# A change to a kernel

A Trainium2 kernel in raw Bass. Each change is traced through the code before it is run; then its result is given, and at the end why.

## The inputs

From the reference program:

~~~python
kernel_name = 'mk_recurrent_d1_jaxref_r4_177763'
_drawn_inputs = setup_inputs
def setup_inputs(seed: int=0):
    np.random.seed(seed)
    _w = jnp.asarray
    def _L0_attn_setup():
        import jax, jax.numpy as jnp
        import numpy as np
        D_INNER = 512
        D_STATE = 16
        DT_RANK = 128
        BATCH = 2
        SEQLEN = 512
        key = jax.random.key(seed)
        ks = jax.random.split(key, 5)
        x = jax.random.normal(ks[0], (BATCH, SEQLEN, D_INNER), dtype=jnp.float32)
        x_proj_w = jax.random.normal(ks[1], (DT_RANK + 2 * D_STATE, D_INNER), dtype=jnp.float32) * (1.0 / np.sqrt(D_INNER))
        dt_proj_w = jax.random.normal(ks[2], (D_INNER, DT_RANK), dtype=jnp.float32) * (1.0 / np.sqrt(DT_RANK))
        dt_proj_b = jax.random.normal(ks[3], (D_INNER,), dtype=jnp.float32) * 0.1
        a_init = jnp.broadcast_to(jnp.arange(1, D_STATE + 1, dtype=jnp.float32)[None, :], (D_INNER, D_STATE))
        A_log = jnp.log(a_init)
        D_param = jnp.ones((D_INNER,), dtype=jnp.float32)
        return {'x': x, 'x_proj_w': x_proj_w, 'dt_proj_w': dt_proj_w, 'dt_proj_b': dt_proj_b, 'A_log': A_log, 'D_param': D_param}
    _L0_attn_in = _L0_attn_setup()
    def _L0_ffn_setup():
        import jax, jax.numpy as jnp
        import numpy as np
        N, S, D = (8, 512, 512)
        O = 512
        E = 8
        K = 2
        key = jax.random.key(seed)
        ks = jax.random.split(key, 5)
        scale_in = 1.0 / np.sqrt(D)
        x = jax.random.normal(ks[0], (N, S, D), dtype=jnp.float32)
        gate_w = jax.random.uniform(ks[1], (D, E), dtype=jnp.float32, minval=-scale_in, maxval=scale_in)
        gate_b = jax.random.uniform(ks[2], (E,), dtype=jnp.float32, minval=-scale_in, maxval=scale_in)
        expert_w = jax.random.uniform(ks[3], (E, D, O), dtype=jnp.float32, minval=-scale_in, maxval=scale_in)
        expert_b = jax.random.uniform(ks[4], (E, O), dtype=jnp.float32, minval=-scale_in, maxval=scale_in)
        return {'x': x, 'gate_w': gate_w, 'gate_b': gate_b, 'expert_w': expert_w, 'expert_b': expert_b}
    _L0_ffn_in = _L0_ffn_setup()
    _d = {'L0_attn_x': _L0_attn_in['x'], 'L0_attn_x_proj_w': _L0_attn_in['x_proj_w'], 'L0_attn_dt_proj_w': _L0_attn_in['dt_proj_w'], 'L0_attn_dt_proj_b': _L0_attn_in['dt_proj_b'], 'L0_attn_A_log': _L0_attn_in['A_log'], 'L0_attn_D_param': _L0_attn_in['D_param'], 'L0_ffn_gate_w': _L0_ffn_in['gate_w'], 'L0_ffn_gate_b': _L0_ffn_in['gate_b'], 'L0_ffn_expert_w': _L0_ffn_in['expert_w'], 'L0_ffn_expert_b': _L0_ffn_in['expert_b']}
    _x0 = _d['L0_attn_x']
    _d['L0_attn_x'] = jax.random.normal(jax.random.fold_in(jax.random.key(seed), 1), (16, 512, 512), dtype=_x0.dtype)
    del _x0
    return _d
def setup_inputs(seed=0):
    import zlib
    import numpy as np
    out = dict(_drawn_inputs(seed))
    spreads = {'L0_attn_D_param': (1.0, 0.2)}
    factors = {}
    for name, (base, spread) in spreads.items():
        noise = np.random.default_rng([zlib.crc32(name.encode()), seed]).standard_normal(out[name].shape)
        drawn = base * np.exp(spread * noise) if base else spread * noise
        out[name] = jnp.asarray(drawn.astype(out[name].dtype))
    for name, factor in factors.items():
        out[name] = (out[name] * factor).astype(out[name].dtype)
    return out
~~~

## The kernel

This version passes the check below. Parts that the changes do not touch are left out, as marked.

~~~python
from contextlib import ExitStack
import concourse.bass as bass
from concourse import mybir
ALU = mybir.AluOpType
ACT = mybir.ActivationFunctionType
AXIS = mybir.AxisListType
F32 = mybir.dt.float32
F32R = mybir.dt.float32r
U32 = mybir.dt.uint32
P = 128
LN_EPS = 1e-5
DA_BANKS = 3
AGAIN = 59
D_SLOTS = 4
DBX_PAIRS = 4
QUAD = 4
STEPS = {0: "Z1", 9: "Z2", 16: "NT0", 18: "NT1", 20: "NT2", 22: "NT3", 24: "NX0", 26: "NX1", 28: "Z3",
         35: "NK", 41: "NR", 42: "NS", 48: "NZ0"}
FIRST_STEPS = {0: "Z1", 9: "Z2", 21: "NT0", 23: "NT1", 25: "NT2", 27: "NT3", 29: "NX0", 31: "NX1", 33: "Z3",
               40: "NK", 45: "NR", 46: "NS", 50: "NZ0"}
LEAD_STEPS = ["NT0", "NT1", "NT2", "NT3", "NX0", "NX1", "NR", "NS", "NZ0", "NK"]
ORDER = list(STEPS.values())
COPY_LAG = 6
DELTA_LAG = 10
DVE_LAG = 7
FRONT = {"stats": (2, 3, 4, 5), "var": 5, "root": 8, "apply": (11, 13, 13, 15), "gate": 32, "rank": 38}
FIRST_FRONT = {"stats": (11, 11, 12, 12), "var": 13, "root": 16, "apply": (19, 19, 20, 20), "gate": 37, "rank": 44}
XD_AT = {62: 0, 7: 1, 31: 2, 46: 3}
XD_ADD_AT = 1
POOL_C = (2, 2, 1, 0)
TILES = 15
TILE_AT = {8 + (i * 36) // 10: i for i in range(TILES)}
FIRST_TILE_AT = {14 + (i * 34) // 10: i for i in range(TILES)}
LAST_TILE_AT = {5 + (i * 34) // 10: i for i in range(TILES)}
TURN_LEAD = 4
EVAC_LAG = 1
RELU_LAG = 7
LOAD_LAG = EVAC_LAG
STORE_LAG = RELU_LAG + 1
ROWS_AT = (61, 63)
COPY_Y_AT = {24: 0, 41: 1, 56: 2, 8: 3}
SIG_AT = ((27, 28, 29), (43, 44, 45), (57, 58, 59), (9, 11, 12))
LAST_SIG_AT = ((27, 28, 29), (43, 44, 45), (47, 48, 49), (51, 53, 54))
FIRST_AT = {3: (0, 1), 4: (2,), 6: (3,)}
SECOND_AT = {5: (0,), 6: (1,), 8: (2, 3)}
SCATTER_AT = {11: (0, 1, 2), 12: (3, 4, 5), 13: (6, 7)}
FIRST_SCATTER_AT = {12: (0, 1, 2), 13: (3, 4, 5), 14: (6, 7)}
def build(nc, x, xw, dw, db, alog, dpar, gw, gb, ew, eb, out):
    B, T, D = x.shape
    R = dw.shape[0]
    N = alog.shape[2]
    E = gw.shape[1]
    DT, TT = D // P, T // P
    UNITS = DT * N
    NQ = N // QUAD
    QUADS = DT * NQ
    NPAIR = N // 2
    PROJ = R + 2 * N + E
    BLK = 2 * TT
    WRING = 3
    CONST = 5 + TILES + E
    CONST_P = CONST + E + 4
    ND = [QUAD - POOL_C[q % NQ] for q in range(QUADS)]
    DVE_C = sum(ND)
    POOL_QUADS = [q for q in range(QUADS) if POOL_C[q % NQ]]
    PQ = len(POOL_QUADS) // DT
    ctx = ExitStack()
    with ctx:
        def sb(name, shape, dt=F32):
            return ctx.enter_context(nc.sbuf_tensor(name, shape, dt))
        def psum(name, shape):
            return ctx.enter_context(nc.psum_tensor(name, shape, F32))
        def sem(name):
            return ctx.enter_context(nc.semaphore(name))
        bc_dram = nc.dram_tensor("bc_rows", (B, 2 * N * T), F32, kind="Internal").ap()
        xs_dram = [nc.dram_tensor(f"xs_rows{i}", (TILES * P, D), F32, kind="Internal").ap() for i in range(2)]
        ys_dram = [nc.dram_tensor(f"ys_rows{i}", (TILES * P, D), F32, kind="Internal").ap() for i in range(2)]
        scan_ps = psum("scan_ps", [P, DA_BANKS, T])
        y_ps = psum("y_ps", [P, 2, TT, P])
        xt_ps = psum("xt_ps", [P, DT, P])
        z_ps = psum("z_ps", [P, D])
        proj_ps = psum("proj_ps", [P, T])
        ident = sb("ident", [P, P])
        tri = sb("tri", [P, P])
        ones = sb("ones", [P, E])
        seg = sb("seg", [P, E * BLK])
        thr = sb("thr", [P, E])
        iota = sb("iota", [P, TILES])
        pidx = sb("pidx", [P, 1])
        pick_f = sb("pick_f", [P, E])
# ... lines 91 to 98 left out
        xn = sb("xn", [P, TT, D])
        stats = sb("stats", [P, TT, 6])
        mv = sb("mv", [P, TT, 2])
        eps = sb("eps", [P, 1])
# ... lines 103 to 171 left out
        gate_step = sem("gate_step")
        hot_ready = sem("hot_ready")
        rank_step = sem("rank_step")
        tiles_min = sem("tiles_min")
        row_sum = sem("row_sum")
        place_hot = sem("place_hot")
        own_ready = sem("own_ready")
        place_sum = sem("place_sum")
        rows_ready = sem("rows_ready")
        tiles_ready = sem("tiles_ready")
        ehot_ready = sem("ehot_ready")
        da_ready = sem("da_ready")
        dbx_ready = sem("dbx_ready")
        scanned = sem("scanned")
        p_ready = sem("p_ready")
        p_used = sem("p_used")
        pp_ready = sem("pp_ready")
        pp_used = sem("pp_used")
        y_used = sem("y_used")
        xt_done = sem("xt_done")
        xst_ready = sem("xst_ready")
        z_done = sem("z_done")
        r_ready = sem("r_ready")
        sig_step = sem("sig_step")
        sig_ready = sem("sig_ready")
        out_step = sem("out_step")
        out_sum = sem("out_sum")
        def from_start(count):
            return max(count, 0) if isinstance(count, int) else count
        def is_last(b):
            return isinstance(b, int) and b == B - 1
        def is_first(b):
            return isinstance(b, int) and b == 0
        def is_second(b):
            return isinstance(b, int) and b == 1
        def step_no(b, name):
            if b is None:
                return LEAD_STEPS.index(name)
            order = [s for s in ORDER if s[0] != "N"] if is_last(b) else ORDER
            return b * len(ORDER) + (len(LEAD_STEPS) + order.index(name))
        def next_step(b, name):
            return step_no(None, name) if is_first(b) else step_no(b - 1, name)
        def steps_at(b):
            return FIRST_STEPS if is_first(b) else STEPS
        def front_at(b):
            return FIRST_FRONT if is_first(b) else FRONT
        def tiles_at(b):
            return FIRST_TILE_AT if is_first(b) else LAST_TILE_AT if is_last(b) else TILE_AT
        def tiles_before(b):
            return {} if is_first(b) else FIRST_TILE_AT if is_second(b) else TILE_AT
        def sig_at(b):
            return LAST_SIG_AT if is_last(b) else SIG_AT
        def delta_step(b, dt):
            return next_step(b, "NZ0") if dt == 0 else step_no(b, f"Z{dt}")
        def bank_of(j):
            return (j if j <= AGAIN else j - 1) % DA_BANKS
        def back(j):
            return next(i for i in range(1, UNITS) if bank_of((j - i) % UNITS) == bank_of(j))
        def on_dve(j):
            return j % QUAD < ND[j // QUAD]
        def dve_no(b, j):
            return b * DVE_C + (sum(ND[:j // QUAD]) + j % QUAD)
        def quad_no(b, q):
            return b * len(POOL_QUADS) + POOL_QUADS.index(q)
        def z_in_y(b, tt):
            return not is_last(b) and not (isinstance(b, int) and b == B - 2 and tt >= 2)
        def z_buf(b, tt):
            if is_last(b):
                return (proj_ps[:], xt_ps[:].rearrange("p c q -> p (c q)"), z_ps[:],
                        y_ps[:, 0].rearrange("p t q -> p (t q)"))[tt]
            if not z_in_y(b, tt):
                return proj_ps[:]
            return y_ps[:, tt % 2].rearrange("p t q -> p (t q)")
        def pair_no(b, k):
            return b * (UNITS // 2) + k
        def tile_no(b, i):
            return b * TILES + i
        def in_ring(pair, par, i):
            return pair * TILES + (par * TILES + i) // 2
        block = ctx.enter_context(nc.Block())
        def over_batches(body):
            for b in range(B):
                body(b, b % 2, b // 2)
        @block.sync
        def _(sp):
            def load_x(b):
                if b > 0:
                    sp.wait_ge(proj_done, next_step(b - 1, "NT3") + 1)
                    sp.wait_ge(sorted_st, b * BLK * 16)
                sp.dma_start(xn[:], x[b].rearrange("(t p) d -> p t d", p=P)).then_inc(x_in, 16)
            def zero_rows(i):
                for t in range(0, TILES, TT):
                    n = min(TT, TILES - t)
                    sp.dma_start(xs_dram[i][t * P:(t + n) * P, :].rearrange("(t p) d -> p t d", p=P),
                                 acc[:, 0:n, :]).then_inc(zero_st[i], 16)
            def send_bc(b):
                sp.wait_ge(proj_used, next_step(b, "NS") + 1)
                sp.dma_start(bc_dram[bass.ds(b, 1), :].rearrange("a (r t) -> (a r) t", t=T),
                             bc_row[:]).then_inc(bc_out, 16)
            def load_bc(b, dst, row, n, done):
                src = bc_dram[bass.ds(b, 1), row * T:(row + n) * T].rearrange("a f -> (a f)").partition_broadcast(P)
                sp.dma_start(dst.rearrange("p n t -> p (n t)"), src).then_inc(done, 16)
            def load_b(b, q):
                load_bc(b, b_sb[:, q * QUAD:(q + 1) * QUAD, :], q * QUAD, QUAD, b_in[q])
            def load_c(b, q):
                load_bc(b, c_sb[:, q * QUAD:q * QUAD + ND[q], :], N + q * QUAD, ND[q], c_in[q])
            def load_cp(b, q):
                load_bc(b, c_sb[:, q * QUAD + ND[q]:(q + 1) * QUAD, :], N + q * QUAD + ND[q], QUAD - ND[q], cp_in[q])
            def next_b(b, q):
                sp.wait_ge(dbx_ready, pair_no(b, 2 * (QUADS - NQ + q) + 1) + 1)
                load_b(b + 1, q)
            def next_c(b, q):
                sp.wait_ge(p_ready, dve_no(b, UNITS - N + q * QUAD + ND[q] - 1) + 1)
                load_c(b + 1, q)
            def next_cp(b, q):
                sp.wait_ge(pp_ready, quad_no(b, QUADS - NQ + q) + 1)
                load_cp(b + 1, q)
# ... lines 289 to 295 left out
            def load_xo(b, tt):
                sp.wait_ge(out_sum, from_start(b * TT + tt - 1))
                sp.dma_start(xo[:, tt % 2], x[b, tt * P:(tt + 1) * P, :]).then_inc(xo_in[tt % 2], 16)
            def store_out(b, tt):
                sp.wait_ge(out_sum, b * TT + tt + 1)
                sp.dma_start(out[b, tt * P:(tt + 1) * P, :], acc[:, tt]).then_inc(out_st[tt], 16)
            def load_first_rows(i):
                sp.wait_ge(sorted_st, BLK * 16)
                sp.dma_start(xs[:, i], xs_dram[0][i * P:(i + 1) * P, :]).then_inc(xs_in[i], 16)
# ... lines 305 to 387 left out
        def _(pool):
# ... lines 389 to 419 left out
            def times_c_quad(b, q):
                no = quad_no(b, q)
                if q < NQ:
                    pool.wait_ge(cp_in[q], (b + 1) * 16)
                pool.wait_ge(scanned, b * UNITS + (q + 1) * QUAD)
                pool.wait_ge(pp_used, from_start(no - 1))
                n, c, slot = (q % NQ) * QUAD + ND[q], QUAD - ND[q], POOL_QUADS.index(q) % 2
                nc.gpsimd.tensor_tensor(pp_sb[:, slot, 0:c], h_sb[:, slot, 0:c], c_sb[:, n:n + c, :],
                                        ALU.mult).then_inc(pp_ready, 1)
            def scatter(b, par, blks):
# ... lines 430 to 435 left out
                for blk in blks:
                    nc.gpsimd.indirect_dma_start(
                        xs_dram[par], bass.IndirectOffsetOnAxis(ap=row_u[:, par, blk:blk + 1], axis=0),
                        xn[:, blk % TT, :], None).then_inc(sorted_st, 16)
            def gather_first(b, par, pair, tts):
                if 0 in tts:
                    pool.wait_ge(ys_out[0], in_ring(pair, par, TILES + 1) * 16)
                    pool.wait_ge(ys_out[1], in_ring(pair, par, TILES) * 16)
                if is_first(b):
                    pool.wait_ge(zero_st[1], 4 * 16)
                for tt in tts:
# ... lines 447 to 452 left out
            def gather_second(b, par, tts):
# ... lines 454 to 456 left out
                for tt in tts:
                    nc.gpsimd.indirect_dma_start(
                        acc[:, tt, :], None, ys_dram[par],
                        bass.IndirectOffsetOnAxis(ap=row_u[:, par, TT + tt:TT + tt + 1], axis=0),
                        compute_op=ALU.add).then_inc(acc_in[tt], 16)
            def batch(b, par, pair):
                before = pair if par else pair - 1
                for j in range(QUADS):
                    dbx_pair(b, 2 * j)
                    dbx_pair(b, 2 * j + 1)
                    if is_first(b) and j == 1:
                        scatter(0, 0, range(BLK))
                    if j - 2 in POOL_QUADS:
                        times_c_quad(b, j - 2)
                    elif j - 2 + QUADS in POOL_QUADS and not is_first(b):
                        times_c_quad(b - 1, j - 2 + QUADS)
                    if not is_first(b):
                        if j in FIRST_AT:
                            gather_first(b - 1, 1 - par, before, FIRST_AT[j])
                        if j in SECOND_AT:
                            gather_second(b - 1, 1 - par, SECOND_AT[j])
                    at = FIRST_SCATTER_AT if is_first(b) else SCATTER_AT
                    if not is_last(b) and j in at:
                        scatter(b + 1, 1 - par, at[j])
                    if is_last(b) and j == QUADS - 1:
                        gather_first(b, par, pair, range(TT))
            over_batches(batch)
            for q in (QUADS - 2, QUADS - 1):
# ... lines 485 to 488 left out
        def _(act):
# ... lines 490 to 494 left out
            def ln_apply(b, tt):
                act.wait_ge(bn_done, (b + 1) * 6)
                nc.scalar.activation(xn[:, tt, :], xn[:, tt, :], ACT.Identity, scale=rstd[:, tt:tt + 1],
                                     bias=shift[:, tt:tt + 1]).then_inc(xn_ready, 1)
            def copy_t(b, par, dt, no):
# ... lines 500 to 503 left out
                nc.scalar.activation(xT[:, par, dt, :], proj_ps[:], ACT.Copy).then_inc(proj_used, 1)
            def copy_tok(b, pair, no):
                act.wait_ge(proj_done, no + 1)
                act.wait_ge(hot_ready, b)
                nc.scalar.activation(tok[:, 2 * pair:2 * pair + 2, :],
                                     proj_ps[:, 0:2 * PROJ].rearrange("p (t r) -> p t r", r=PROJ),
                                     ACT.Copy).then_inc(proj_used, 1)
            def copy_dun(no):
                act.wait_ge(proj_done, no + 1)
                nc.scalar.activation(dun[:], proj_ps[:], ACT.Copy).then_inc(proj_used, 1)
            def copy_bc(b, no):
                act.wait_ge(proj_done, no + 1)
                act.wait_ge(bc_out, b * 16)
                nc.scalar.activation(bc_row[:], proj_ps[0:2 * N, :], ACT.Copy).then_inc(proj_used, 1)
            def softplus(b, dt, no, part):
                k = b * DT + dt
                bias = db_sb[:, dt:dt + 1]
                exp_part = u_sb[:, dt % 2, :]
                if part == 0:
                    act.wait_ge(proj_done, no + 1)
                    act.wait_ge(dbx_ready, from_start((k - 1) * NPAIR))
                    nc.scalar.activation(exp_part, proj_ps[:], ACT.Abs, bias=bias).then_inc(sp_step, 1)
                    nc.scalar.activation(proj_ps[:], proj_ps[:], ACT.Relu, bias=bias).then_inc(sp_max, 1)
                if part == 1:
                    act.wait_ge(sp_step, k * 2 + 1)
                    nc.scalar.activation(exp_part, exp_part, ACT.Exp, scale=-1.0).then_inc(sp_step, 1)
                if part == 2:
                    act.wait_ge(sp_step, k * 2 + 2)
                    nc.scalar.activation(exp_part, exp_part, ACT.Ln, bias=1.0).then_inc(sp_ready, 1)
            def keep_delta(b, dt):
                act.wait_ge(u_ready, b * DT + dt + 1)
                nc.scalar.activation(delta[:, dt % 2, :], proj_ps[:], ACT.Copy).then_inc(proj_used, 1)
            def times_d(b, par, dt):
                act.wait_ge(proj_used, next_step(b, f"NT{dt}") + 1)
                act.wait_ge(xd_used, b * DT + dt)
                nc.scalar.activation(xD[:], xT[:, par, dt, :], ACT.Copy,
                                     scale=dpar_sb[:, dt:dt + 1]).then_inc(xd_ready, 1)
            def da_unit(b, j):
                dt, n = j // N, j % N
                u = b * UNITS + j
                if n == 0:
                    act.wait_ge(proj_used, delta_step(b, dt) + 1)
                r = back(j)
                before, of = (j - r, b) if j >= r else (j - r + UNITS, b - 1)
                if on_dve(before):
                    act.wait_ge(p_ready, from_start(dve_no(of, before) + 1))
                else:
                    act.wait_ge(scanned, from_start(u - r + 1))
                nc.scalar.activation(scan_ps[:, bank_of(j), :], delta[:, dt % 2, :], ACT.Exp,
                                     scale=a_sb[:, dt, n:n + 1]).then_inc(da_ready, 1)
            def copy_y(b, par, dt):
                k = b * DT + dt
                act.wait_ge(p_used, dve_no(b, dt * N + N - QUAD + ND[dt * NQ + NQ - 1] - 1) + 1)
                act.wait_ge(pp_used, (k + 1) * PQ)
                act.wait_ge(out_sum, from_start((b - 1) * TT))
                nc.scalar.activation(s_sb[:, par, :, dt * P:(dt + 1) * P], y_ps[:, dt % 2],
                                     ACT.Copy).then_inc(y_used, 1)
            def keep_turned(b, par, i):
                g = tile_no(b, i)
                act.wait_ge(xt_done, g + 1)
                act.wait_ge(z_done, from_start(g - 1))
                nc.scalar.activation(xsT[:, (par * TILES + i) % 2], xt_ps[:], ACT.Copy).then_inc(xst_ready, 1)
            def tile_relu(b, par, pair, i):
                slot = (par * TILES + i) % 2
                act.wait_ge(z_done, tile_no(b, i) + 1)
                act.wait_ge(ys_out[slot], in_ring(pair, par, i) * 16)
                nc.scalar.activation(r_sb[:, slot], z_ps[:], ACT.Relu, scale=0.5).then_inc(r_ready, 1)
            def load_rows(b, par, i):
                slot = (par * TILES + i) % 2
                act.wait_ge(xt_done, from_start(tile_no(b, i) - 1))
                if i < 2:
                    act.wait_ge(sorted_st, (b + 1) * BLK * 16)
                nc.scalar.dma_start(xs[:, slot], xs_dram[par][i * P:(i + 1) * P, :]).then_inc(xs_in[slot], 16)
            def store_rows(b, par, i):
                slot = (par * TILES + i) % 2
                act.wait_ge(r_ready, tile_no(b, i) + 1)
                if i == 0:
                    for tt in range(TT):
                        act.wait_ge(acc_in[tt], from_start((b - 1) * 32))
                nc.scalar.dma_start(ys_dram[par][i * P:(i + 1) * P, :], r_sb[:, slot]).then_inc(ys_out[slot], 16)
            def sigmoid(b, tt, part):
                c = b * TT * 2 + tt * 2
                z = z_buf(b, tt)
                if part == 0:
                    act.wait_ge(y_used, b * DT + DT if is_last(b) else b * DT + DT + 1 + (tt if z_in_y(b, tt) else 0))
                    act.wait_ge(acc_in[tt], (b + 1) * 32)
                    if not is_last(b) or tt == 0:
                        act.wait_ge(out_sum, from_start(b * TT + tt))
                    nc.scalar.activation(z, acc[:, tt], ACT.Exp, scale=-1.0).then_inc(sig_step, 1)
                if part == 1:
                    act.wait_ge(sig_step, c + 1)
                    nc.scalar.activation(z, z, ACT.Ln, bias=1.0).then_inc(sig_step, 1)
                if part == 2:
                    act.wait_ge(sig_step, c + 2)
                    nc.scalar.activation(z, z, ACT.Exp, scale=-1.0).then_inc(sig_ready, 1)
            act.add_instruction(mybir.InstLoadActFuncSet(
                name=nc.get_next_instruction_name(), act_func_set_id=6,
                engine=mybir.EngineType.Activation))
            act.wait_ge(eps_set, 1)
            ln_root(0)
            for tt in range(TT):
                ln_apply(0, tt)
            act.wait_ge(w_const, 9 * 16)
            nc.scalar.activation(a_sb[:], a_sb[:], ACT.Exp).then_inc(a_exp, 1)
            for dt in range(DT):
                copy_t(0, 0, dt, step_no(None, f"NT{dt}"))
            for pair in range(2):
                copy_tok(0, pair, step_no(None, f"NX{pair}"))
            copy_dun(step_no(None, "NR"))
            copy_bc(0, step_no(None, "NS"))
            for part in range(3):
                softplus(0, 0, step_no(None, "NZ0"), part)
            keep_delta(0, 0)
            times_d(0, 0, 0)
            act.wait_ge(a_ready, 1)
            def batch(b, par, pair):
                nxt = not is_last(b)
                steps, front, sig = steps_at(b), front_at(b), sig_at(b)
                tiles, before = tiles_at(b), tiles_before(b)
                for j in range(UNITS):
                    if j - LOAD_LAG in tiles and tiles[j - LOAD_LAG] + 2 < TILES:
                        load_rows(b, par, tiles[j - LOAD_LAG] + 2)
                    if j in ROWS_AT and nxt:
                        load_rows(b + 1, 1 - par, ROWS_AT.index(j))
                    if j - STORE_LAG in tiles:
                        store_rows(b, par, tiles[j - STORE_LAG])
                    if j - STORE_LAG + UNITS in before:
                        store_rows(b - 1, 1 - par, before[j - STORE_LAG + UNITS])
                    if j == front["root"] and nxt:
                        ln_root(b + 1)
                    for tt in range(TT):
                        if j == front["apply"][tt] and nxt:
                            ln_apply(b + 1, tt)
                    name = steps.get(j - COPY_LAG)
                    if name and (nxt or name[0] != "N"):
                        no = step_no(b, name)
                        if name[:2] == "NT":
                            copy_t(b + 1, 1 - par, int(name[2]), no)
                        elif name[:2] == "NX":
                            copy_tok(b + 1, int(name[2]), no)
                        elif name == "NR":
                            copy_dun(no)
                        elif name == "NS":
                            copy_bc(b + 1, no)
                    for part in range(3):
                        name = steps.get(j - COPY_LAG - part)
                        if name == "NZ0" and nxt:
                            softplus(b + 1, 0, step_no(b, name), part)
                        elif name and name[0] == "Z":
                            softplus(b, int(name[1]), step_no(b, name), part)
                    name = steps.get(j - DELTA_LAG)
                    if name == "NZ0" and nxt:
                        keep_delta(b + 1, 0)
                    elif name and name[0] == "Z":
                        keep_delta(b, int(name[1]))
                    if j in XD_AT and XD_AT[j] > 0:
                        times_d(b, par, XD_AT[j])
                    elif j in XD_AT and nxt:
                        times_d(b + 1, 1 - par, 0)
                    if j - EVAC_LAG in tiles:
                        keep_turned(b, par, tiles[j - EVAC_LAG])
                    if j - RELU_LAG in tiles:
                        tile_relu(b, par, pair, tiles[j - RELU_LAG])
                    if j - RELU_LAG + UNITS in before:
                        tile_relu(b - 1, 1 - par, pair if par else pair - 1, before[j - RELU_LAG + UNITS])
                    if j in COPY_Y_AT:
                        if COPY_Y_AT[j] < DT - 1:
                            copy_y(b, par, COPY_Y_AT[j])
                        elif not is_first(b):
                            copy_y(b - 1, 1 - par, DT - 1)
                    for part in range(3):
                        for tt in range(TT - 1):
                            if j == sig[tt][part] and not is_first(b):
                                sigmoid(b - 1, tt, part)
                        if j == SIG_AT[TT - 1][part] and not is_first(b) and not is_second(b):
                            sigmoid(b - 2, TT - 1, part)
                        if j == LAST_SIG_AT[TT - 1][part] and is_last(b):
                            sigmoid(b - 1, TT - 1, part)
                    da_unit(b, j)
            over_batches(batch)
            copy_y(B - 1, 1, DT - 1)
            for tt in range(TT):
                for part in range(3):
                    sigmoid(B - 1, tt, part)
        @block.vector
        def _(dve):
            def ln_stats(b, tt):
                dve.wait_ge(x_in, (b + 1) * 16)
                nc.vector.bn_stats(stats[:, tt, :], xn[:, tt, :]).then_inc(bn_done if tt == TT - 1 else bn_part, 1)
            def ln_var(b):
                dve.wait_ge(bn_part, (b + 1) * (TT - 1))
                dve.wait_ge(bn_done, b * 6 + 1)
                nc.vector.memset(pad[:], 0.0)
                for tt in range(TT):
                    last = nc.vector.bn_aggr(mv[:, tt, :], stats[:, tt, :])
                last.then_inc(bn_done, 1)
            def ln_newton(b):
                dve.wait_ge(ln_act, b * 2 + 2)
                c = b * 6 + 2
                for tt in range(TT):
                    last = nc.vector.tensor_scalar(newt[:, tt:tt + 1], mv[:, tt, 1:2], LN_EPS, rstd[:, tt:tt + 1],
                                                   ALU.add, ALU.mult)
                last.then_inc(bn_done, 1)
                dve.wait_ge(bn_done, c + 1)
                for tt in range(TT):
                    last = nc.vector.tensor_scalar(newt[:, tt:tt + 1], newt[:, tt:tt + 1], rstd[:, tt:tt + 1], -0.5,
                                                   ALU.mult, ALU.mult)
                last.then_inc(bn_done, 1)
                dve.wait_ge(bn_done, c + 2)
                for tt in range(TT):
                    last = nc.vector.tensor_scalar(rstd[:, tt:tt + 1], newt[:, tt:tt + 1], 1.5, rstd[:, tt:tt + 1],
                                                   ALU.add, ALU.mult)
                last.then_inc(bn_done, 1)
# ... lines 717 to 721 left out
            def delta_u(b, par, dt):
                k = b * DT + dt
                dve.wait_ge(sp_ready, k + 1)
                dve.wait_ge(sp_max, k + 1)
                nc.vector.tensor_tensor(proj_ps[:], proj_ps[:], u_sb[:, dt % 2, :], ALU.add).then_inc(d_sum, 1)
                dve.wait_ge(d_sum, k + 1)
                dve.wait_ge(proj_used, next_step(b, f"NT{dt}") + 1)
                nc.vector.tensor_tensor(u_sb[:, dt % 2, :], proj_ps[:], xT[:, par, dt, :],
                                        ALU.mult).then_inc(u_ready, 1)
            GATE_CHAIN = 3
            def gate(b):
                dve.wait_ge(proj_used, next_step(b, "NX1") + 1)
                c = b * GATE_CHAIN
                nc.vector.memset(pad[:], 0.0)
                for tt in range(TT):
                    last = nc.vector.max(top[:, tt, :], tok[:, tt, R + 2 * N:])
                last.then_inc(gate_step, 1)
                dve.wait_ge(gate_step, c + 1)
                nc.vector.memset(pad[:], 0.0)
                for tt in range(TT):
                    last = nc.vector.max_index(topi[:, tt, :], top[:, tt, :], tok[:, tt, R + 2 * N:])
                last.then_inc(gate_step, 1)
                dve.wait_ge(gate_step, c + 2)
                nc.vector.tensor_reduce(topf[:], topi[:, :, 0:2].unsqueeze(3), AXIS.X, ALU.max).then_inc(gate_step, 1)
                dve.wait_ge(gate_step, c + 3)
                for k in range(2):
                    for tt in range(TT):
                        last = nc.vector.tensor_scalar(hot[:, :, k * TT + tt], iota[:, 0:E + 1], topf[:, tt, k:k + 1], None,
                                                       ALU.is_equal)
                last.then_inc(hot_ready, 1)
            RANK_CHAIN = 9
            def rank(b, par):
                no = next_step(b, "NK")
                c = b * RANK_CHAIN
                within, total = proj_ps[:, 0:E * BLK], proj_ps[:, E * BLK:2 * E * BLK]
                incl, chosen = proj_ps[:, 2 * E * BLK:3 * E * BLK], proj_ps[:, 3 * E * BLK:4 * E * BLK]
                tiles_of, tiles_to = proj_ps[:, 4 * E * BLK:4 * E * BLK + E], proj_ps[:, 4 * E * BLK + E:4 * E * BLK + 2 * E]
                expert_of = proj_ps[:, 4 * E * BLK + 2 * E:4 * E * BLK + 2 * E + TILES]
                row_of = proj_ps[:, 4 * E * BLK + 4 * E:4 * E * BLK + 4 * E + BLK]
                flat = place[:].rearrange("p e k -> p (e k)")
                by_place = chosen.rearrange("p (e k) -> p e k", k=BLK)
                by_expert = incl.rearrange("p (e k) -> p e k", k=BLK)
                dve.wait_ge(proj_done, no + 1)
                nc.vector.tensor_tensor_scan(incl, seg[:], total, 0.0, ALU.mult, ALU.add).then_inc(rank_step, 1)
                dve.wait_ge(rank_step, c + 1)
                nc.vector.tensor_tensor(over[:], by_expert[:, :, BLK - 1].unsqueeze(2).to_broadcast([P, E, E]),
                                        thr[:].unsqueeze(1).to_broadcast([P, E, E]), ALU.is_gt).then_inc(rank_step, 1)
                dve.wait_ge(rank_step, c + 2)
                nc.vector.tensor_reduce(tiles_of, over[:], AXIS.X, ALU.add).then_inc(rank_step, 1)
                nc.vector.tensor_reduce(tiles_own[:], over[:], AXIS.X, ALU.add).then_inc(own_ready, 1)
                dve.wait_ge(rank_step, c + 3)
                nc.vector.tensor_tensor_scan(tiles_to, ones[:], tiles_of, 0.0, ALU.mult,
                                             ALU.add).then_inc(rank_step, 1)
                dve.wait_ge(rank_step, c + 4)
                dve.wait_ge(own_ready, b + 1)
                nc.vector.tensor_tensor(tiles_from[:], tiles_to, tiles_own[:], ALU.subtract).then_inc(rank_step, 1)
                nc.vector.tensor_tensor(upto[:], tiles_to.unsqueeze(1).to_broadcast([P, TILES, E]),
                                        iota[:].unsqueeze(2).to_broadcast([P, TILES, E]), ALU.is_le
                                        ).then_inc(rank_step, 1)
                dve.wait_ge(rank_step, c + 5)
                nc.vector.scalar_tensor_tensor(place[:], tiles_from[:].unsqueeze(2).to_broadcast([P, E, BLK]),
                                               float(P), by_expert, ALU.mult, ALU.add).then_inc(rank_step, 1)
                dve.wait_ge(rank_step, c + 7)
                nc.vector.tensor_tensor(flat, flat, total, ALU.subtract).then_inc(rank_step, 1)
                nc.vector.tensor_reduce(expert_of, upto[:], AXIS.X, ALU.add).then_inc(rank_step, 1)
                dve.wait_ge(rank_step, c + 8)
                nc.vector.tensor_tensor(chosen, flat, within, ALU.add).then_inc(place_sum, 1)
                dve.wait_ge(rank_step, c + 9)
                nc.vector.tensor_scalar(expert_of, expert_of, float(E - 1), None, ALU.min).then_inc(tiles_min, 1)
                dve.wait_ge(place_sum, b + 1)
                nc.vector.tensor_tensor(place[:], by_place, hot[:, 0:E, :], ALU.mult).then_inc(place_hot, 1)
                dve.wait_ge(tiles_min, b + 1)
                nc.vector.tensor_copy(expert_u[:, par, :], expert_of).then_inc(tiles_ready, 1)
                nc.vector.tensor_scalar(expert_hot[:, par, :], expert_of, pidx[:, 0:1], None,
                                        ALU.is_equal).then_inc(ehot_ready, 1)
                dve.wait_ge(place_hot, b + 1)
                nc.vector.tensor_reduce(row_of, place[:].rearrange("p e k -> p k e"), AXIS.X,
                                        ALU.add).then_inc(row_sum, 1)
                dve.wait_ge(row_sum, b + 1)
                for tt in range(TT):
                    dve.wait_ge(acc_in[tt], from_start((b - 1) * 32))
                nc.vector.tensor_copy(row_u[:, par, :], row_of).then_inc(rows_ready, 1)
                dve.wait_ge(rows_ready, b + 1)
                dve.wait_ge(ehot_ready, b + 1)
                nc.vector.memset(pad[:], 0.0).then_inc(proj_used, 1)
            def scan(b, j):
                u = b * UNITS + j
                q, r = j // QUAD, j % QUAD
                dve.wait_ge(da_ready, u + 1)
                if r % 2 == 0:
                    dve.wait_ge(dbx_ready, pair_no(b, j // 2) + 1)
                bank = scan_ps[:, bank_of(j), :]
                state = bank
                if not on_dve(j):
                    dve.wait_ge(pp_ready, from_start(quad_no(b, q) - 1))
                    state = h_sb[:, POOL_QUADS.index(q) % 2, r - ND[q], :]
                nc.vector.tensor_tensor_scan(state, bank, dbx[:, j // 2 % DBX_PAIRS, r % 2, :], 0.0,
                                             ALU.mult, ALU.add).then_inc(scanned, 1)
            def times_c(b, j):
                dt, n = j // N, j % N
                u = b * UNITS + j
                dve.wait_ge(scanned, u + 1)
                if dt == 0 and n % QUAD == 0:
                    dve.wait_ge(c_in[n // QUAD], (b + 1) * 16)
                dve.wait_ge(p_used, from_start(dve_no(b, j) - D_SLOTS + 1))
                nc.vector.tensor_tensor(p_sb[:, dve_no(0, j) % D_SLOTS, :], scan_ps[:, bank_of(j), :], c_sb[:, n, :],
                                        ALU.mult).then_inc(p_ready, 1)
            def combine(b, par, tt):
                c = b * TT * 2 + tt * 2
                z = z_buf(b, tt)
                dve.wait_ge(sig_ready, b * TT + tt + 1)
                dve.wait_ge(acc_in[tt], (b + 1) * 32)
                nc.vector.tensor_tensor(z, z, acc[:, tt], ALU.mult).then_inc(out_step, 1)
                dve.wait_ge(y_used, (b + 1) * DT)
                dve.wait_ge(out_step, c + 1)
                nc.vector.tensor_tensor(z, z, s_sb[:, par, tt], ALU.mult).then_inc(out_step, 1)
                dve.wait_ge(out_step, c + 2)
                dve.wait_ge(xo_in[tt % 2], (b * 2 + tt // 2 + 1) * 16)
                nc.vector.tensor_tensor(acc[:, tt], z, xo[:, tt % 2], ALU.add).then_inc(out_sum, 1)
            nc.vector.memset(acc[:], 0.0).then_inc(acc_zero, 1)
            nc.vector.memset(eps[:], LN_EPS).then_inc(eps_set, 1)
            for tt in range(TT):
                ln_stats(0, tt)
            ln_var(0)
            ln_newton(0)
            dve.wait_ge(a_exp, 1)
            nc.vector.tensor_scalar(a_sb[:], a_sb[:], -1.0, None, ALU.mult).then_inc(a_ready, 1)
            dve.wait_ge(const_p, CONST_P)
            nc.vector.scalar_tensor_tensor(pick_f[:], iota[:, 0:E], 1.0, pick_f[:], ALU.add, ALU.mult).then_inc(eb_step, 1)
            nc.vector.memset(eb_sb[:].bitcast(F32), 0.0).then_inc(eb_step, 1)
            dve.wait_ge(eb_step, 2)
            dve.wait_ge(w_const, 9 * 16)
            nc.vector.tensor_reduce(pidx[:], pick_f[:], AXIS.X, ALU.add).then_inc(eb_step, 1)
            for lo in (0, 32):
                nc.vector.tensor_copy(eb_sb[lo:lo + E, :], s_sb[lo:lo + E, 0, 0, :]).then_inc(eb_step, 1)
            dve.wait_ge(eb_step, 5)
            nc.vector.tensor_scalar(pidx[:], pidx[:], -1.0, None, ALU.add).then_inc(eb_step, 1)
            nc.vector.tensor_tensor(eb_sb[32:32 + E, :], s_sb[32:32 + E, 0, 0, :], eb_sb[32:32 + E, :].bitcast(F32),
                                    ALU.subtract).then_inc(eb_step, 1)
            gate(0)
            delta_u(0, 0, 0)
            dve.wait_ge(eb_step, 7)
            rank(0, 0)
            def batch(b, par, pair):
                nxt = not is_last(b)
                steps, front, sig = steps_at(b), front_at(b), sig_at(b)
                for j in range(UNITS):
                    scan(b, j)
                    if nxt:
                        for tt in range(TT):
                            if j == front["stats"][tt]:
                                ln_stats(b + 1, tt)
                        if j == front["var"]:
                            ln_var(b + 1)
                        if j == front["root"]:
                            ln_newton(b + 1)
                        if j == front["gate"]:
                            gate(b + 1)
                        if j == front["rank"]:
                            rank(b + 1, 1 - par)
                    name = steps.get(j - DVE_LAG)
                    if name and name[0] == "Z":
                        delta_u(b, par, int(name[1]))
                    if name == "NZ0" and nxt:
                        delta_u(b + 1, 1 - par, 0)
                    for tt in range(TT - 1):
                        if j == sig[tt][2] and not is_first(b):
                            combine(b - 1, 1 - par, tt)
                    if j == SIG_AT[TT - 1][2] and not is_first(b) and not is_second(b):
                        combine(b - 2, par, TT - 1)
                    if j == LAST_SIG_AT[TT - 1][2] and is_last(b):
                        combine(b - 1, 1 - par, TT - 1)
                    if j >= 1 and on_dve(j - 1):
                        times_c(b, j - 1)
                    if j == 0 and not is_first(b):
                        times_c(b - 1, UNITS - 1)
            over_batches(batch)
            times_c(B - 1, UNITS - 1)
            for tt in range(TT):
                combine(B - 1, 1, tt)
        @block.tensor
        def _(pe):
            def bank_free(no):
                pe.wait_ge(proj_used, no)
            def turn_x(b, dt, no):
                bank_free(no)
                if dt == 0:
                    pe.wait_ge(xn_ready, (b + 1) * TT)
                for tt in range(TT):
                    last = nc.tensor.matmul(proj_ps[:, tt * P:(tt + 1) * P], xn[:, tt, dt * P:(dt + 1) * P],
                                            ident[:], start=True, stop=True, is_transpose=True)
                last.then_inc(proj_done, 1)
            def x_proj_gate(par, half, no):
                bank_free(no)
                for tt in (2 * half, 2 * half + 1):
                    for c in range(DT):
                        last = nc.tensor.matmul(proj_ps[:, (tt % 2) * PROJ:(tt % 2 + 1) * PROJ],
                                                xT[:, par, c, tt * P:(tt + 1) * P], xwg_sb[:, c, :],
                                                start=(c == 0), stop=(c == DT - 1), skip_group_check=True)
                    last = nc.tensor.matmul(proj_ps[:, (tt % 2) * PROJ + R + 2 * N:(tt % 2 + 1) * PROJ],
                                            ones[0:1, 0:1].to_broadcast([1, P]), gb_sb[0:1, :],
                                            start=False, stop=True, skip_group_check=True)
                last.then_inc(proj_done, 1)
            def turn_tok(lo, hi, no):
                bank_free(no)
                for tt in range(TT):
                    last = nc.tensor.matmul(proj_ps[0:hi - lo, tt * P:(tt + 1) * P], tok[:, tt, lo:hi],
                                            ident[:], start=True, stop=True, is_transpose=True)
                last.then_inc(proj_done, 1)
# ... lines 931 to 937 left out
            def dt_proj(dt, no):
                bank_free(no)
                nc.tensor.matmul(proj_ps[:], dw_sb[:, dt * P:(dt + 1) * P], dun[:],
                                 start=True, stop=True).then_inc(proj_done, 1)
            def turn_rows(b, par, pair, i):
                g = tile_no(b, i)
                slot = (par * TILES + i) % 2
                pe.wait_ge(xs_in[slot], (in_ring(pair, par, i) + 1) * 16)
                pe.wait_ge(xst_ready, g)
                for c in range(DT):
# ... lines 948 to 950 left out
            def tile(b, par, i):
# ... lines 952 to 955 left out
                if i == 0:
                    pe.wait_ge(ehot_ready, b + 1)
                    if is_first(b):
                        pe.wait_ge(eb_step, 7)
                pe.wait_ge(r_ready, g)
# ... lines 961 to 996 left out
            def steps_for(name, b, par, no):
                if name[:2] == "NT":
                    turn_x(b, int(name[2]), no)
                elif name[:2] == "NX":
                    x_proj_gate(par, int(name[2]), no)
                elif name == "NR":
                    turn_tok(0, R, no)
                elif name == "NS":
                    turn_tok(R, R + 2 * N, no)
                elif name == "NK":
                    count_rows(b, no)
                elif name == "NZ0":
                    dt_proj(0, no)
            pe.wait_ge(const_p, CONST_P)
            for name in LEAD_STEPS:
                if name == "NX0":
                    pe.wait_ge(w_const, 9 * 16)
                steps_for(name, 0, 0, step_no(None, name))
            def batch(b, par, pair):
                steps, tiles = steps_at(b), tiles_at(b)
                for j in range(UNITS):
                    name = steps.get(j)
                    if name and name[0] == "N":
                        if not is_last(b):
                            steps_for(name, b + 1, 1 - par, step_no(b, name))
                    elif name:
                        dt_proj(int(name[1]), step_no(b, name))
                    if j + TURN_LEAD in tiles:
                        turn_rows(b, par, pair, tiles[j + TURN_LEAD])
                    if j in tiles:
                        tile(b, par, tiles[j])
                    if on_dve(j):
                        add_y(b, j)
                    if j % QUAD == 2:
                        q = j // QUAD - 2
                        if q in POOL_QUADS:
                            add_y_quad(b, q)
                        elif q + QUADS in POOL_QUADS and not is_first(b):
                            add_y_quad(b - 1, q + QUADS)
            over_batches(batch)
# ... lines 1037 to 1039 left out
_SHAPES = {"out": (16, 512, 512)}
def kernel(L0_attn_x, L0_attn_x_proj_w, L0_attn_dt_proj_w, L0_attn_dt_proj_b, L0_attn_A_log, L0_attn_D_param,
# ... lines 1042 to 1046 left out
    def lay(a):
        return np.ascontiguousarray(a)
    def by_tile(a):
        a = np.asarray(a)
        return lay(np.moveaxis(a.reshape(a.shape[0] // 128, 128, *a.shape[1:]), 0, 1))
# ... lines 1052 to 1064 left out
    args = [nc.dram_tensor(f"in_{n}", a.shape, mb.dt.from_np(a.dtype), kind="ExternalInput").ap()
            for n, a in arrays.items()]
    out = nc.dram_tensor("out", _SHAPES["out"], mb.dt.float32, kind="ExternalOutput").ap()
    build(nc, *args, out)
    r = run_bass_kernel_spmd(nc, [{f"in_{n}": a for n, a in arrays.items()}], core_ids=[0])
    return r.results[0]["out"]
~~~

## The check

Each version is built for the chip and then run in the instruction-level simulator with its race detector on. The run must end, and the outputs must be finite and agree with the reference within bounds. A version can fail by a data race, a semaphore race, a deadlock, NaN or inf, wrong values, a read of memory that it has not written, or a refusal by the build. The simulator fills memory that was never written with NaN and refuses most reads of bytes that still belong to an earlier tile.

## Change 1, to the kernel above

~~~diff
--- before.py
+++ after.py
@@ -14,32 +14,36 @@
 D_SLOTS = 4
 DBX_PAIRS = 4
 QUAD = 4
-STEPS = {0: "Z1", 9: "Z2", 16: "NT0", 18: "NT1", 20: "NT2", 22: "NT3", 24: "NX0", 26: "NX1", 28: "Z3",
-         35: "NK", 41: "NR", 42: "NS", 48: "NZ0"}
+STEPS = {0: "Z1", 9: "Z2", 16: "NT0", 18: "NT1", 20: "NT2", 22: "NT3", 24: "NX0", 27: "NX1", 30: "Z3",
+         38: "NK", 43: "NR", 45: "NS", 50: "NZ0"}
 FIRST_STEPS = {0: "Z1", 9: "Z2", 21: "NT0", 23: "NT1", 25: "NT2", 27: "NT3", 29: "NX0", 31: "NX1", 33: "Z3",
                40: "NK", 45: "NR", 46: "NS", 50: "NZ0"}
 LEAD_STEPS = ["NT0", "NT1", "NT2", "NT3", "NX0", "NX1", "NR", "NS", "NZ0", "NK"]
 ORDER = list(STEPS.values())
-COPY_LAG = 6
-DELTA_LAG = 10
-DVE_LAG = 7
-FRONT = {"stats": (2, 3, 4, 5), "var": 5, "root": 8, "apply": (11, 13, 13, 15), "gate": 32, "rank": 38}
+COPY_AT = {7: "Z1", 15: "Z2", 22: "NT0", 24: "NT1", 26: "NT2", 28: "NT3", 31: "NX0", 34: "NX1", 38: "Z3",
+           48: "NR", 50: "NS", 56: "NZ0"}
+FIRST_COPY_AT = {7: "Z1", 15: "Z2", 27: "NT0", 29: "NT1", 31: "NT2", 33: "NT3", 35: "NX0", 37: "NX1", 39: "Z3",
+                 51: "NR", 52: "NS", 56: "NZ0"}
+DELTA_AT = {11: "Z1", 20: "Z2", 42: "Z3", 60: "NZ0"}
+FIRST_DELTA_AT = {11: "Z1", 20: "Z2", 43: "Z3", 60: "NZ0"}
+FRONT = {"stats": (2, 3, 4, 5), "var": 5, "root": 8, "apply": (11, 14, 15, 16), "gate": 34, "rank": 41}
 FIRST_FRONT = {"stats": (11, 11, 12, 12), "var": 13, "root": 16, "apply": (19, 19, 20, 20), "gate": 37, "rank": 44}
-XD_AT = {62: 0, 7: 1, 31: 2, 46: 3}
+XD_AT = {62: 0, 6: 1, 31: 2, 47: 3}
 XD_ADD_AT = 1
 POOL_C = (2, 2, 1, 0)
 TILES = 15
-TILE_AT = {8 + (i * 36) // 10: i for i in range(TILES)}
+TILE_AT = {j: i for i, j in enumerate((6, 9, 12, 16, 20, 25, 30, 34, 37, 41, 44, 48, 51, 55, 59))}
 FIRST_TILE_AT = {14 + (i * 34) // 10: i for i in range(TILES)}
 LAST_TILE_AT = {5 + (i * 34) // 10: i for i in range(TILES)}
 TURN_LEAD = 4
 EVAC_LAG = 1
-RELU_LAG = 7
+RELU_LAG = 6
+BUSY_UNITS = range(16, 35)
 LOAD_LAG = EVAC_LAG
-STORE_LAG = RELU_LAG + 1
+STORE_LAG = 1
 ROWS_AT = (61, 63)
-COPY_Y_AT = {24: 0, 41: 1, 56: 2, 8: 3}
-SIG_AT = ((27, 28, 29), (43, 44, 45), (57, 58, 59), (9, 11, 12))
+COPY_Y_AT = {24: 0, 41: 1, 56: 2, 9: 3}
+SIG_AT = ((28, 29, 30), (43, 44, 46), (57, 58, 59), (10, 11, 12))
 LAST_SIG_AT = ((27, 28, 29), (43, 44, 45), (47, 48, 49), (51, 53, 54))
 FIRST_AT = {3: (0, 1), 4: (2,), 6: (3,)}
 SECOND_AT = {5: (0,), 6: (1,), 8: (2, 3)}
@@ -217,8 +221,14 @@
             return FIRST_FRONT if is_first(b) else FRONT
         def tiles_at(b):
             return FIRST_TILE_AT if is_first(b) else LAST_TILE_AT if is_last(b) else TILE_AT
-        def tiles_before(b):
-            return {} if is_first(b) else FIRST_TILE_AT if is_second(b) else TILE_AT
+        def relus_at(b):
+            return {j + RELU_LAG + (j in BUSY_UNITS): i for j, i in tiles_at(b).items()}
+        def relus_before(b):
+            return {} if is_first(b) else relus_at(b - 1)
+        def copies_at(b):
+            return FIRST_COPY_AT if is_first(b) else COPY_AT
+        def deltas_at(b):
+            return FIRST_DELTA_AT if is_first(b) else DELTA_AT
         def sig_at(b):
             return LAST_SIG_AT if is_last(b) else SIG_AT
         def delta_step(b, dt):
@@ -618,15 +628,16 @@
             act.wait_ge(a_ready, 1)
             def batch(b, par, pair):
                 nxt = not is_last(b)
-                steps, front, sig = steps_at(b), front_at(b), sig_at(b)
-                tiles, before = tiles_at(b), tiles_before(b)
+                front, sig = front_at(b), sig_at(b)
+                tiles, relus, before = tiles_at(b), relus_at(b), relus_before(b)
+                copies, deltas = copies_at(b), deltas_at(b)
                 for j in range(UNITS):
                     if j - LOAD_LAG in tiles and tiles[j - LOAD_LAG] + 2 < TILES:
                         load_rows(b, par, tiles[j - LOAD_LAG] + 2)
                     if j in ROWS_AT and nxt:
                         load_rows(b + 1, 1 - par, ROWS_AT.index(j))
-                    if j - STORE_LAG in tiles:
-                        store_rows(b, par, tiles[j - STORE_LAG])
+                    if j - STORE_LAG in relus:
+                        store_rows(b, par, relus[j - STORE_LAG])
                     if j - STORE_LAG + UNITS in before:
                         store_rows(b - 1, 1 - par, before[j - STORE_LAG + UNITS])
                     if j == front["root"] and nxt:
@@ -634,7 +645,7 @@
                     for tt in range(TT):
                         if j == front["apply"][tt] and nxt:
                             ln_apply(b + 1, tt)
-                    name = steps.get(j - COPY_LAG)
+                    name = copies.get(j)
                     if name and (nxt or name[0] != "N"):
                         no = step_no(b, name)
                         if name[:2] == "NT":
@@ -646,12 +657,12 @@
                         elif name == "NS":
                             copy_bc(b + 1, no)
                     for part in range(3):
-                        name = steps.get(j - COPY_LAG - part)
+                        name = copies.get(j - part)
                         if name == "NZ0" and nxt:
                             softplus(b + 1, 0, step_no(b, name), part)
                         elif name and name[0] == "Z":
                             softplus(b, int(name[1]), step_no(b, name), part)
-                    name = steps.get(j - DELTA_LAG)
+                    name = deltas.get(j)
                     if name == "NZ0" and nxt:
                         keep_delta(b + 1, 0)
                     elif name and name[0] == "Z":
@@ -662,10 +673,10 @@
                         times_d(b + 1, 1 - par, 0)
                     if j - EVAC_LAG in tiles:
                         keep_turned(b, par, tiles[j - EVAC_LAG])
-                    if j - RELU_LAG in tiles:
-                        tile_relu(b, par, pair, tiles[j - RELU_LAG])
-                    if j - RELU_LAG + UNITS in before:
-                        tile_relu(b - 1, 1 - par, pair if par else pair - 1, before[j - RELU_LAG + UNITS])
+                    if j in relus:
+                        tile_relu(b, par, pair, relus[j])
+                    if j + UNITS in before:
+                        tile_relu(b - 1, 1 - par, pair if par else pair - 1, before[j + UNITS])
                     if j in COPY_Y_AT:
                         if COPY_Y_AT[j] < DT - 1:
                             copy_y(b, par, COPY_Y_AT[j])
@@ -864,7 +875,7 @@
             rank(0, 0)
             def batch(b, par, pair):
                 nxt = not is_last(b)
-                steps, front, sig = steps_at(b), front_at(b), sig_at(b)
+                copies, front, sig = copies_at(b), front_at(b), sig_at(b)
                 for j in range(UNITS):
                     scan(b, j)
                     if nxt:
@@ -879,7 +890,7 @@
                             gate(b + 1)
                         if j == front["rank"]:
                             rank(b + 1, 1 - par)
-                    name = steps.get(j - DVE_LAG)
+                    name = copies.get(j - 1)
                     if name and name[0] == "Z":
                         delta_u(b, par, int(name[1]))
                     if name == "NZ0" and nxt:
~~~

### Trace

1. The hunks, in order.
 - Constants: `STEPS` (PE positions of the `proj_ps` steps) moves NX1, Z3, NK, NR, NS, NZ0. `COPY_AT`, `DELTA_AT` and their FIRST forms replace three lags. `FRONT`, `XD_AT`, `TILE_AT`, `RELU_LAG` (7 to 6, plus 1 in `BUSY_UNITS`), `STORE_LAG`, `COPY_Y_AT` and `SIG_AT` move.
 - Helpers: `relus_at`, `relus_before`, `copies_at`, `deltas_at`; `tiles_before` is gone.
 - ACT batch: stores, copies, softplus, `keep_delta` and `tile_relu` take the new maps. Touches `proj_used`, `sp_step`, `r_ready`, `ys_out`, `z_ps`, `r_sb`.
 - DVE batch: `delta_u` is placed at `copies.get(j - 1)`.
 - No buffer, shape, operand or semaphore is added.

2. Constants: UNITS = 64, QUADS = 16, ND = 2, 2, 3, 4 repeating. Does the order behind `step_no` change? `ORDER` still reads Z1 Z2 NT0..NT3 NX0 NX1 Z3 NK NR NS NZ0. The values of `COPY_AT` follow the same order without NK, whose `proj_used` increment comes from `rank`. Each Z increments in `keep_delta`: 11 lies before the Z2 copy at 15, 20 before NT0's at 22, 42 before NR's at 48, and 60 before the next Z1 at 7. In the first batch 43 precedes 51. PE gates every step with `bank_free(no)`, so only one owner of `proj_ps` is open at a time. The counts agree.

3. Does every relu and store happen once? `TILE_AT` is 6, 9, 12, 16, 20, 25, 30, 34, 37, 41, 44, 48, 51, 55, 59. The relus fall at 12, 15, 18, 23, 27, 32, 37, 41, 43, 47, 50, 54, 57, 61, 65: fifteen distinct keys in rising order. First batch: 20, 24, 27, 31, 34, 38, 41, 43, 47, 50, 54, 57, 60, 64, 67. Last: 11, 14, 17, 21, 25, 29, 32, 35, 39, 41, 45, 48, 51, 55, 58. No dictionary key collides. Key 65 runs at unit 1 of the next batch through `j + UNITS in before`, and its store at unit 2; keys 64 and 67 are stored at units 1 and 4. The store is always one unit after its relu, and `tile_relu` waits `ys_out[slot]` for the earlier store of that slot, so `r_sb` has no overwrite in flight and no two stores share a semaphore in flight.

4. PE waiting on ACT for `proj_ps`. NT0 at PE 16 needs `keep_delta` at ACT 20; NT1 18 needs 22; NT2 20 needs 24; NT3 22 needs 26; NX0 24 needs 28; NX1 27 needs 31; Z3 30 needs 34; NK 38 needs 42. The distance is 4 units. Can ACT reach p+4 while PE stands at p? `da_unit(p+3)` needs unit p consumed. If p is on DVE, `times_c(p)` runs at DVE p+1 and needs only the product four DVE units back added. For p = 30 that is unit 25, and PE has issued through 29. If p is pooled, `scanned` suffices. Closed for mid batches.

5. Case NK. DVE 41 sits in `rank` for NK, PE 38 waits for ACT 42. ACT 42 needs `da_unit(41)`, which waits `scanned` of unit 38 (pooled), done at DVE 38. `keep_delta` needs `u_ready` from DVE 39, whose `sp_ready` comes from ACT 40; `da_unit(39)` there needs unit 36, multiplied at DVE 37. ACT 41's `copy_y(dt 1)` needs `pp_used` through quad 6, added at PE 34. ACT 42's `load_rows(11)` needs tile 9 turned, at PE 41 - 4 = 37. Every source lies before the blocked positions.

6. Case gate. DVE 34 waits the NX1 copy at ACT 34, whose `da_unit(33)` needs product 30 from DVE 31; NX1 itself was issued at PE 27. Then `times_c(33)` follows. PE 34 waits relu 6 at ACT 37, which needs `da_unit(36)` and product 33 from DVE 34: no return to PE 34.

7. The tile chain. `tile(i)` waits `r_ready` for relu i-1. Gaps from PE to ACT are 3, 3, 2, 3, 2, 2, 3, 4, 2, 3, 2, 3, 2, 2. The widest is PE 37 against ACT 41: `da_unit(40)` needs product 37 at DVE 38, which needs unit 31 added; PE has done 36. The relu stands before `copy_y` in ACT 41. `turn_rows(i)` at T-4 needs `keep_turned(i-1)` at T(i-1)+1, at most 2 ahead, and that keep needs only tile i-3 in `z_done`. `load_rows(i+2)` at T(i)+1 precedes the turn at T(i+2)-4, since two tiles are at least 6 apart. Across batches, tile 0 at PE 6 needs the last relu at ACT 1, or ACT 3 after batch 0. The loads at 61 and 63 need turns 13 and 14, at PE 51 and 55.

8. Late steps. NR at PE 43 follows rank; NS at PE 45 waits the NR copy at ACT 48, where `da_unit(47)` needs product 44 (DVE 45, with unit 37 added). NZ0 at PE 50 waits `copy_bc` at ACT 50, fed by PE 45. The softplus parts run at 56, 57, 58, DVE 57 waits ACT 58 and `da_unit(57)` waits only scan 54. `keep_delta` at 60 precedes `times_d` at 62 and unit 0.

9. Are `delta` and `u_sb` overwritten early? Slot 1 is written at 11 and 42 (users end at 63 and 31), slot 0 at 20 and 60 (users end at 15 and 47). Reads and writes of `delta` are on ACT, and each `keep_delta` waits `u_ready`, whose `delta_u` DVE issues after its `da_ready` waits for those users. `u_sb` is guarded by `dbx_ready >= (k-1)*NPAIR`: Z3 at 38 needs sixteen pairs, which Pool supplies by its iteration 7. In the other direction, each `da_unit` of a new dt waits `proj_used`.

10. Output path. `copy_y` of dt 3 at 9 precedes the sigmoid at 10, which waits `y_used` for exactly that copy. Parts 10, 11, 12 with combine at DVE 12 release Pool's gather at iteration 6, where pairs up to unit 27 are already issued. Parts 28..30 end before dt 2 at unit 32, and 43..46 before dt 3 at 48; the guard at the start of `add_y` is left out. In the last batch `z_buf` uses `proj_ps` from 47, after Z3's `keep_delta` at 42, which itself waited `u_ready`.

11. Front and XD. ln_apply ends at ACT 16, NT0 at PE 16 waits `xn_ready`. `times_d` at 6 and 47 waits `xd_used`. Rank at DVE 41 feeds Pool 11, which has issued dbx up to unit 47; DVE 41 needs none beyond.

12. The sync engine's schedule and `load_w` are left out, so the position of `send_bc` (now fed by ACT 50) against the weight loads is not visible. No printed line gives a cycle.

13. Weighing: the riskiest new access is NK at PE 38 against `keep_delta` at ACT 42 and rank at DVE 41. It closes by `pe.wait_ge(proj_used, no)` together with the DVE 39 `delta_u`, which precedes rank. The moves alter positions only, and each shared buffer keeps its semaphore. The forecast is a pass, with residual doubt about the unseen sync order.

Verdict before the run: it passes the check (chance of passing: 86 in 100).

### Result

The version passed the check. It also gave the right result on a Trainium2 chip.

## Why change 1 passed

A near version deadlocked:

~~~text
DeadlockException: Deadlock detected!
simulate(): machine quiescent with 16 timeline(s) still parked — deadlock:
  Core 0: PE waits for ACT, ACT waits for PE.
  Core 0: PE is stuck at I-22949 (Matmult, kernel.py:939): proj_used (Sem146) is 33 and must be >= 34. ACT I-8285 (Activation, kernel.py:523) would add 1, but comes 1 instruction after I-8283, where ACT is stuck; 174 more instructions would add to it.
  Core 0: ACT is stuck at I-8283 (DMACopy, kernel.py:586): xt_done (Sem173) is 26 and must be >= 27. PE I-22958 (Matmult, kernel.py:959) would add 1, but comes 8 instructions after I-22949, where PE is stuck; 213 more instructions would add to it.
[cut]
~~~

From that version to this one:

~~~diff
--- before.py
+++ after.py
@@ -16,5 +16,5 @@
 QUAD = 4
 STEPS = {0: "Z1", 9: "Z2", 16: "NT0", 18: "NT1", 20: "NT2", 22: "NT3", 24: "NX0", 27: "NX1", 30: "Z3",
-         38: "NK", 43: "NR", 44: "NS", 50: "NZ0"}
+         38: "NK", 43: "NR", 45: "NS", 50: "NZ0"}
 FIRST_STEPS = {0: "Z1", 9: "Z2", 21: "NT0", 23: "NT1", 25: "NT2", 27: "NT3", 29: "NX0", 31: "NX1", 33: "Z3",
                40: "NK", 45: "NR", 46: "NS", 50: "NZ0"}
@@ -22,5 +22,5 @@
 ORDER = list(STEPS.values())
 COPY_AT = {7: "Z1", 15: "Z2", 22: "NT0", 24: "NT1", 26: "NT2", 28: "NT3", 31: "NX0", 34: "NX1", 38: "Z3",
-           49: "NR", 50: "NS", 56: "NZ0"}
+           48: "NR", 50: "NS", 56: "NZ0"}
 FIRST_COPY_AT = {7: "Z1", 15: "Z2", 27: "NT0", 29: "NT1", 31: "NT2", 33: "NT3", 35: "NX0", 37: "NX1", 39: "Z3",
                  51: "NR", 52: "NS", 56: "NZ0"}
~~~

The deciding place is NS on PE against the NR copy on ACT. PE runs a unit's step before `turn_rows(b, par, pair, tiles[j + TURN_LEAD])`; ACT runs `load_rows(b, par, tiles[j - LOAD_LAG] + 2)` before its copy. `TILE_AT` puts tile 11 at 48, so its turn is issued at PE 44 and `load_rows` of tile 13 at ACT 49, where `xt_done` must cover tile 11.

The near version had NS at PE 44 and the NR copy at ACT 49. In batch 1, NS waits `proj_used` >= 10 + 13 + 11 = 34, and `copy_dun` would supply the last increment. ACT stands one instruction earlier in `load_rows`, at `xt_done` >= 15 + 13 - 1 = 27, which PE's turn of tile 11 would supply, behind NS. These are the message's 33 of 34 and 26 of 27.

Here `45: "NS"` puts NS after the turn at PE 44, and `48: "NR"` puts the copy before the load at ACT 49. From the printed order, either move alone breaks this cycle; each alone is not run. The other steps of `STEPS` wait at most four units ahead, while a load at ACT T+1 needs a turn from PE T-4, five units back. In the first batch NS at PE 46 waits five units ahead, for the copy at ACT 51, but `FIRST_TILE_AT` has no tile at 50, so no load closes that cycle. The deciding rule comes from the code: two queues may not each wait for an increment that stands behind the other's blocked wait.

The trace in hindsight. The forecast was right. Step 8 decided it: it pairs NS at PE 45 with the NR copy at ACT 48 and follows `da_unit(47)` back to product 44. It does not ask about the load of tile 13 at ACT 49 or the turn of tile 11 at PE 44, the edge on which the near version hung. Step 7 checks the loads inside a batch only against their later turns; the right kind of check, a load against the turn it waits for, is made only for `load_rows(11)` in step 5 and for the loads at 61 and 63 in step 7. Step 10 left the guard in `add_y` open and step 12 the sync order; the pass settles that neither broke this version in the simulator.

To carry over. When hand-placed positions on two in-order queues move, check each cross-queue wait against every wait the other queue meets before the increment, including row loads in the same unit and the order of calls inside it.
